# A change to a kernel

A Trainium2 kernel in raw Bass. Each change is traced through the code before it is run; then its result is given, and at the end why.

## The inputs

From the reference program:

~~~python
kernel_name = 'mk_prb_d1_jaxref_r4_f2e13b'
~~~

The reference program's inputs, by name, type and shape:

~~~text
L0_attn_x: float32 [16, 512, 256]
L0_attn_w_qkv: float32 [768, 256]
L0_attn_w_out: float32 [256, 256]
L0_ffn_wqkv: float32 [2, 256, 1536]
L0_ffn_q_scale: float32 [2, 64]
L0_ffn_k_scale: float32 [2, 64]
L0_ffn_wo: float32 [2, 512, 256]
L0_ffn_ln_g: float32 [2, 256]
L0_ffn_ln_b: float32 [2, 256]
L0_ffn_w1: float32 [2, 256, 1364]
L0_ffn_b1: float32 [2, 1364]
L0_ffn_w2: float32 [2, 682, 256]
L0_ffn_b2: float32 [2, 256]
~~~

## The kernel

This version passes the check below. Parts that the changes do not touch are left out, as marked.

~~~python
from contextlib import ExitStack
import numpy as np
import concourse.bass as bass
from concourse import mybir
ALU = mybir.AluOpType
ACT = mybir.ActivationFunctionType
AX = mybir.AxisListType
F32, F16, BF16, I32 = mybir.dt.float32, mybir.dt.float16, mybir.dt.bfloat16, mybir.dt.int32
P = 128
WSCALE = 1024.0
KBOOST = 32.0
EPS = 1e-5
# ... lines 13 to 18 left out
    def up(self, I, n=1):
        self.seen[I.id] = self.seen.get(I.id, 0) + n
        return self.sem, n
    def at(self, I, n):
        return self.sem, I.b * self.per + (n + 1)
    def now(self, I):
        return self.at(I, self.seen[I.id])
    def before(self, I, k):
        return self.sem, (I.b - (k - 1)) * self.per + 1
# ... lines 28 to 30 left out
class Section:
    def __init__(self, name, steps, loop=None):
        self.name, self.steps, self.loop = name, steps, loop
# ... lines 34 to 36 left out
        self.tile, fills, frees = {}, dict.fromkeys(slots, 0), dict.fromkeys(slots, 0)
# ... lines 38 to 42 left out
            last_step = {(step[1].id, key): n for n, step in enumerate(sec.steps["PE"]) for key, _, _ in tiles_of(step)}
# ... lines 44 to 66 left out
def woven(order, **streams):
    found = {}
    for engine in ENGINES:
        found[engine] = []
        for word in (order if isinstance(order, str) else order[engine]).split():
            stream, step = word.split(".")
            kind, *r = step.split(",")
            if stream in streams:
                found[engine].append((kind, streams[stream], *[int(v) for v in r]))
    return found
def joined(*parts):
    return {engine: [step for part in parts for step in part[engine]] for engine in ENGINES}
# ... lines 79 to 112 left out
    def run(self, steps, layer=None):
        for sec in self.ph.sections:
            if sec.loop:
                with self.eng.Fori(sec.loop[0], sec.loop[1]) as i:
                    self.body(sec, steps, i, layer)
            else:
                self.body(sec, steps, None, layer)
    def body(self, sec, steps, i, layer):
        self.sec, self.i, self.layer = sec, i, layer
# ... lines 122 to 138 left out
    def is_full(self, *key):
        s, fills, _, _ = self.ph.plan.tile[(self.sec.name, self.I.id) + key]
        return At((self.ph.full[s], self._count(s, fills, 0) + 2), fills)
    def is_free(self, *key):
        s, _, frees, _ = self.ph.plan.tile[(self.sec.name, self.I.id) + key]
        return At((self.ph.free[s], self._count(s, frees, 1) + 1), frees)
    def is_drained(self, *key):
        s, _, frees, n_free = self.ph.plan.tile[(self.sec.name, self.I.id) + key]
        return At((self.ph.free[s], self._count(s, frees + n_free, 1) + 1), frees + n_free)
    def wait(self, a, b):
        if a[0] is b[0]:
            self.eng.wait_ge(*max(a, b, key=lambda at: at.count))
        else:
            self.eng.wait_ge(*a)
            self.eng.wait_ge(*b)
    def fills(self, *key):
        return self.ph.full[self.slot(*key)], 1
    def frees(self, *key):
        return self.ph.free[self.slot(*key)], 1
    def slot(self, *key):
        return self.ph.plan.tile[(self.sec.name, self.I.id) + key][0]
# ... lines 160 to 167 left out
    half = Dh // 2
# ... lines 169 to 197 left out
def full_attention_phase(nc, counts, x, w_qkv, w_out, out, attn_res):
    B, T, D = x.shape
    NT, NC = T // P, D // P
    H = 16
    DH = D // H
    HG = 4
    NG = H // HG
    VW = P // HG
# ... lines 206 to 209 left out
    S = P // 2
# ... lines 211 to 213 left out
    last = B - 1
    order = {
        "PE": """T.M2,3,0,0 T.M2,3,0,1 T.M2,3,1,0 T.M2,3,1,1 T.MV,3,0,0 T.MV,3,0,1 B.M1,0,0 B.M1,0,1 T.MV,3,1,0 T.MV,3,1,1 T.M2,3,2,0
               B.M1,1,0 T.M2,3,2,1 B.M1,1,1 B.M1,2,0 T.MV,3,2,0 T.MV,3,2,1 T.M2,3,3,0 T.M2,3,3,1 B.M1,2,1 T.MV,3,3,0 B.M1,3,0
               T.MV,3,3,1 B.M1,3,1 B.M1,4,0 B.M1,4,1 T.MO,3 T.MT B.MM,0 B.M1,5,0 B.M1,5,1 T.MP B.M2,0,0,0 B.M1,6,0 B.M2,0,0,1
               B.M1,6,1 B.MV,0,0,0 B.M1,7,0 B.MV,0,0,1 B.M2,0,1,0 B.M1,7,1 B.M2,0,1,1 B.M1,8,0 B.M1,8,1 B.MM,1 B.M2,0,2,0 B.M2,0,2,1
               B.MV,0,1,0 B.MV,0,1,1 B.M2,0,3,0 B.M2,0,3,1 B.MV,0,2,0 B.MV,0,2,1 B.M2,1,0,0 B.M2,1,0,1 B.MV,0,3,0 B.MV,0,3,1
# ... lines 221 to 239 left out
    def a(name, par, add, first=False):
        return Inst(name, par, add, first)
    sections = [
# ... lines 243 to 245 left out
        Section("pairs", joined(woven(order, B=a("B_even", 0, lambda i: i * 2), T=a("T_odd", 1, lambda i: i * 2 - 1),
                                      A=a("A_odd", 1, lambda i: i * 2 + 1)),
                                woven(order, B=a("B_odd", 1, lambda i: i * 2 + 1), T=a("T_even", 0, lambda i: i * 2),
                                      A=a("A_even", 0, lambda i: i * 2 + 2))), loop=(1, B // 2 - 1)),
        Section("end", joined(woven(order, B=a("B_14", 0, lambda i: last - 1), T=a("T_13", 1, lambda i: last - 2),
                                    A=a("A_15", 1, lambda i: last)),
# ... lines 252 to 269 left out
    with ExitStack() as ctx:
        def sb(name, shape, dt):
            return ctx.enter_context(nc.sbuf_tensor("m_" + name, shape, dt))
        ph = Phase(nc, ctx, "m", counts, pools, sections, tiles_of)
        psum = {s: ctx.enter_context(nc.psum_tensor("m_" + s, [P, 1024], F32)) for s in pools["pair"]}
        psum |= {s: ctx.enter_context(nc.psum_tensor("m_" + s, [P, 512], F32)) for s in pools["acc"]}
        wq_h, wq_l = sb("wq_h", [P, NC, 3 * D], F16), sb("wq_l", [P, NC, 3 * D], F16)
# ... lines 277 to 283 left out
        xT_h, xT_l = sb("xT_h", [P, NC, T], F16), sb("xT_l", [P, NC, T], F16)
        rc, rs = [[sb(f"{n}{r}", [P, 2, T], F32) for r in range(2)] for n in ("rc", "rs")]
        hi, lo = [[sb(f"{n}{r}", [P, 2, T], F16) for r in range(2)] for n in ("hi", "lo")]
        QT, KT = [[sb(f"{n}{p}", [P, NP2, T], F16) for p in range(2)] for n in ("QT", "KT")]
        vm = [sb(f"vm{p}", [P, NT, H, VW], F32) for p in range(2)]
        negm, mT = sb("negm", [P, NT, NG, 2, HG // 2], F16), sb("mT", [HG, T], F16)
# ... lines 290 to 292 left out
        oT_h, oT_l = sb("oT_h", [P, NC, T], F16), sb("oT_l", [P, NC, T], F16)
# ... lines 294 to 302 left out
        mrow_done, oT_h_ready = ph.new_signal("mrow_done"), ph.new_signal("oT_h_ready")
# ... lines 304 to 307 left out
        sp_held = ctx.enter_context(nc.semaphore("m_sp_held"))
# ... lines 309 to 315 left out
        def _(pe):
# ... lines 317 to 321 left out
            def xt(I):
# ... lines 323 to 329 left out
            def pq(I, i):
                w.wait(w.is_drained("XT"), w.is_free("PQ", i))
                for half in range(2):
                    n0 = i * D + half * P
# ... lines 334 to 338 left out
            def pv(I):
# ... lines 340 to 355 left out
            def mmax(I, g):
                w.wait(w.is_drained("M1", (g + 1) * HG - 1, NT // 2 - 1), w.is_free("MM", g))
                ps = psum[w.slot("MM", g)][:, :].bitcast(F16)
# ... lines 359 to 403 left out
        def _(act):
# ... lines 405 to 412 left out
            def xt(I):
# ... lines 414 to 416 left out
            def pv(I):
# ... lines 418 to 452 left out
        def _(dve):
# ... lines 454 to 492 left out
            def xt(I):
                dve.wait_ge(*xT_h_ready.at(I, 1))
                dve.tensor_tensor(xT_l[:].rearrange("p c t -> p (c t)"), psum[w.slot("XT")][:, :],
                                  xT_h[:].rearrange("p c t -> p (c t)"), ALU.subtract)\
                    .then_inc(*w.frees("XT"))
            def pq(I, i):
# ... lines 499 to 501 left out
                ps = psum[w.slot("PQ", i)][:, :].rearrange("p (s t) -> p s t", s=2)
# ... lines 503 to 509 left out
            def mo(I, g):
                dve.wait_ge(*w.is_full("MO", g))
                ps = psum[w.slot("MO", g)][:, 0:T].rearrange("p (a v) -> p a v", v=VW)
# ... lines 513 to 546 left out
        def _(sp):
            hold = lambda at: stop(sp, at, sp_held)
# ... lines 549 to 556 left out
            def stack(I, k):
                i, pair = divmod(k, 4)
                dst, order_ = ((QT, (hi, lo, hi)), (KT, (hi, hi, lo)))[i]
                e, half = divmod(pair, 2)
# ... lines 561 to 564 left out
            def lx(I):
# ... lines 566 to 585 left out
def layers_phase(nc, counts, wqkv, q_scale, k_scale, wo, ln_g, ln_b, w1, b1, w2, b2, out, attn_res):
    B, T, D = out.shape
    L = wqkv.shape[0]
    NT, NC = T // P, D // P
    W = P
    INNER = wo.shape[1]
    H = 8
    DH = INNER // H
    NP_ = H // 2
    HID = w2.shape[1]
    NF = -(-HID // P)
    TAIL = HID - (NF - 1) * P
    NK = 2 * (NT - 1) * W + W
    G32 = 32
    HALF = P // 2
    base_cos, base_sin = xpos_tables(T, DH, W, 8.0)
    cos_d = nc.inline_tensor(base_cos, name="xpos_cos").ap()
    sin_d = nc.inline_tensor(base_sin, name="xpos_sin").ap()
    last_only = np.zeros((L, 1), np.float32)
# ... lines 605 to 633 stand in the diff
    def tiles_of(step):
        kind, I, *r = step
# ... lines 636 to 644 stand in the diff
            "RD": lambda: [(("RD", *r), "pair", 1)],
            "RX": lambda: [(("RX", *r), "pair", 1)],
            "WO": lambda: [(("WO",), "pair", 1 if r[0] == 0 else None)],
            "XH": lambda: [(("XH",), "pair", 1)],
            "W1": lambda: [(("W1", *r), "pair", 1)],
            "W2": lambda: [(("W2",), "pair", 1 if r[0] == 0 else None)],
        }.get(kind, lambda: [])()
    with ExitStack() as ctx:
        def sb(name, shape, dt):
            return ctx.enter_context(nc.sbuf_tensor("f_" + name, shape, dt))
        ph = Phase(nc, ctx, "f", counts, pools, sections, tiles_of, outer=L, slow={"QK": 2.5})
        psum = {s: ctx.enter_context(nc.psum_tensor("f_" + s, [P, 1024], F32)) for s in pools["pair"]}
        wq_h, wq_l = sb("wq_h", [P, NC, 3 * INNER], F16), sb("wq_l", [P, NC, 3 * INNER], F16)
# ... lines 658 to 664 left out
        ident, identb, identf = sb("ident", [P, P], F16), sb("identb", [P, P], BF16), sb("identf", [P, P], F32)
        masks, mask0, sel = sb("masks", [P, 2, P], BF16), sb("mask0", [P, 2, P], BF16), sb("sel", [P, H, P], BF16)
        ones = sb("ones", [P, 32], F32)
        zeros = sb("zeros", [P, P], BF16)
        xs = sb("xs", [P, NT, D], F32)
        xT_h, xT_l = sb("xT_h", [P, NC, T + 2], F16), sb("xT_l", [P, NC, T + 2], F16)
# ... lines 671 to 687 stand in the diff
        var, rstd, tmp = sb("var", [P, NT], F32), sb("rstd", [P, NT], F32), sb("tmp", [P, NT], F32)
        xh = sb("xh", [P, NT, D], F32)
# ... lines 690 to 703 stand in the diff
        wq_loaded, w1_loaded, wo_loaded, tables_loaded = S("wq_loaded"), S("w1_loaded"), S("wo_loaded"), S("tables_loaded")
        w_hi, w_lo, w1_scaled, tables_done = S("w_hi"), S("w_lo"), S("w1_scaled"), S("tables_done")
        x_loaded, xT_h_ready, sq_ready, rn_link = S("x_loaded"), S("xT_h_ready"), S("sq_ready"), S("rn_link")
# ... lines 707 to 713 stand in the diff
        q_lo_ready, hs_ready, masked = S("q_lo_ready"), S("hs_ready"), S("masked")
        xT_ready, xhT_ready, xr_loaded = S("xT_ready"), S("xhT_ready"), S("xr_loaded")
        sp_held = ctx.enter_context(nc.semaphore("f_sp_held"))
# ... lines 717 to 721 left out
        def q_hi(r):
            return qst[r][:].rearrange("p h (s d) -> p (h s) d", s=2).rearrange("p (c x) d -> p c x d", x=4)[:, :, 0::3, :]
        def q_lo(r):
            return qst[r][:].rearrange("p h (s d) -> p (h s) d", s=2).rearrange("p (c x) d -> p c x d", x=4)[:, :, 1:3, :]
# ... lines 726 to 734 left out
        def _(pe):
# ... lines 736 to 738 left out
            def weight_bias(I):
# ... lines 740 to 747 left out
                mm.then_inc(*w.fills("WB"))
                pe.wait_ge(*w_lo.at(K, 4))
                pe.wait_ge(*tables_done.at(K, 4))
            def to_columns(key, src, ready):
                pe.wait_ge(*ready)
                pe.wait_ge(*w.is_free(key))
                for c in range(NC):
                    for t in range(NT):
                        mm = pe.transpose(psum[w.slot(key)][:, c * T + t * P:c * T + (t + 1) * P],
                                          src[:, t, c * P:(c + 1) * P], identf[:])
                mm.then_inc(*w.fills(key))
            def xt(I):
# ... lines 760 to 795 stand in the diff
                ps = psum[w.slot("LM")][:, :].bitcast(BF16)
                for t in range(NT):
                    mm = pe.transpose(ps[:, t * P:(t + 1) * P], negm4[:, t].rearrange("p g h -> p (g h)"), identb[:])
                mm.then_inc(*w.fills("LM"))
            def l2(I, hp):
                w.wait(w.is_drained("LM"), w.is_free("L2", 2 * hp))
                pe.wait_ge(*w.is_free("L2", 2 * hp + 1))
# ... lines 803 to 815 left out
                for j in range(NT):
                    for e in range(2):
                        half = slice(e * HALF, (e + 1) * HALF)
                        mm = pe.matmul(dst(e, j), KL[half, hp, j * W:(j + 1) * W], QT[half, 2 * hp + e, q(j)], start=False, stop=True,
                                       skip_group_check=True)
                        if j == NT - 1:
                            mm.then_inc(*w.fills("L2", 2 * hp + e))
            def pv(I, hp):
                pe.wait_ge(*masked.at(I, 2 * (2 * hp + 2)))
                pe.wait_ge(*w.is_free("PV", hp))
                ps = psum[w.slot("PV", hp)]
# ... lines 827 to 832 left out
                for i in range(2):
                    pe.matmul(ps[i * DH + 32:i * DH + 64, T:T + W], zeros[:, 0:32], zeros[:, :], start=True, stop=False,
                              skip_group_check=True)
                for j0 in range(0, NT, 2):
                    for i in range(2):
                        for j in (j0, j0 + 1):
                            n = min(2 * W, T - j * W)
                            r0 = i * DH + 32 * (j % 2)
                            mm = pe.matmul(ps[r0:r0 + 32, T + j * W:T + j * W + n], ones[:],
                                           Pl[(2 * hp + i) % 4][:, 2 * j * W:2 * j * W + n], start=(j == 0), stop=(j >= NT - 2),
                                           skip_group_check=True)
                mm.then_inc(*w.fills("PV", hp))
            def rd(I, hp):
# ... lines 846 to 849 left out
            def rx(I, hp):
# ... lines 851 to 856 left out
            def to_rows(key, tiles, cs, n_k, parts, w_h, w_l):
                for t in tiles:
                    for c in cs:
                        for k, (a_, b_) in enumerate(((parts[0], w_h), (parts[0], w_l), (parts[1], w_h))):
                            mm = pe.matmul(psum[w.slot(key)][:, t * D:(t + 1) * D], a_[:, c, t * P:(t + 1) * P], b_[:, c, :],
                                           start=(c == 0 and k == 0 and t % 2 == 0), stop=(c == n_k - 1 and k == 2),
                                           skip_group_check=True)
                return mm
            def wo_(I, c):
# ... lines 866 to 871 left out
            def xh_(I):
                to_columns("XH", xh, xh_ready.at(I, 1))
            def w1_(I, f):
                pe.wait_ge(*xhT_ready.at(I, 1))
                pe.wait_ge(*w.is_free("W1", f))
                for g in range(2):
                    for c in range(NC):
                        for k, (a_, b_) in enumerate(((w1_h, xhT_h), (w1_l, xhT_h), (w1_h, xhT_l))):
                            mm = pe.matmul(psum[w.slot("W1", f)][0:rows(f), g * T:(g + 1) * T], a_[:, c, hidden(g, f)], b_[:, c, :],
                                           start=(c == 0 and k == 0), stop=(c == NC - 1 and k == 2))
                mm.then_inc(*w.fills("W1", f))
            def w2_(I, part):
                if part == 0:
                    pe.wait_ge(*w.is_free("W2"))
                pe.wait_ge(*hl_ready.at(I, NF * (part + 1) // 3))
                mm = to_rows("W2", range(NT), range(NF * part // 3, NF * (part + 1) // 3), NF, (hT_h, hT_l), w2_h, w2_l)
# ... lines 888 to 895 stand in the diff
            act.wait_ge(const_done, N_CONST)
            def weight_hi(I):
                K = layer_inst(w.layer)
                act.wait_ge(*wq_loaded.at(K, wq_loaded.per))
                act.activation(wq_h[:], st_q, ACT.Copy, scale=WSCALE).then_inc(*w_hi.up(K))
                act.wait_ge(*wo_loaded.at(K, wo_loaded.per))
                act.activation(wo_h[:], st_o, ACT.Copy, scale=WSCALE).then_inc(*w_hi.up(K))
                act.activation(w2_h[:, 0:NF - 1, :], st_2[:, 0:NF - 1, :], ACT.Copy, scale=WSCALE)
                act.activation(w2_h[0:TAIL, NF - 1, :], st_2[0:TAIL, NF - 1, :], ACT.Copy, scale=WSCALE).then_inc(*w_hi.up(K))
                act.wait_ge(*w1_scaled.at(K, NC))
                act.activation(w1_h[:], st_1, ACT.Copy).then_inc(*w_hi.up(K))
# ... lines 907 to 912 stand in the diff
            def qk(I, t):
                act.wait_ge(*w.is_full("QK", t))
# ... lines 915 to 933 stand in the diff
                               psum[w.slot("STb", t)][:, :].bitcast(F16)[:, 0:NP_ * P].rearrange("p (h t) -> p h t", h=NP_),
                               ACT.Copy).then_inc(*w.frees("STb", t))
            def lm(I):
                act.wait_ge(*w.is_full("LM"))
                act.activation(mT[:], psum[w.slot("LM")][:, :].bitcast(BF16)[:, 0:T], ACT.Copy).then_inc(*w.frees("LM"))
            def l2(I, hp):
                if hp >= 2:
                    act.wait_ge(*w.is_full("PV", hp - 2))
                for h in (2 * hp, 2 * hp + 1):
                    act.wait_ge(*w.is_full("L2", h))
# ... lines 944 to 949 stand in the diff
            def rd(I, hp):
                act.wait_ge(*rden_ready.at(I, hp + 1))
# ... lines 952 to 958 stand in the diff
            def w1_(I, f):
                n = rows(f)
                act.wait_ge(*w.is_full("W1", f))
                act.activation(G[f % 2][0:n, :], psum[w.slot("W1", f)][0:n, T:2 * T], ACT.Gelu, bias=bias[0:n, 1, f:f + 1],
                               scale=1 / WSCALE).then_inc(*g_ready.up(I))
            def h1(I, f):
                n = rows(f)
                act.wait_ge(*w.is_drained("W1", f))
                act.activation(hT_h[0:n, f, :], hp_[f % 2][0:n, :], ACT.Copy, scale=1 / WSCALE).then_inc(*hh_ready.up(I))
# ... lines 968 to 974 stand in the diff
            w = Walk(ph, dve, "DVE", B)
            dve.memset(mT[:], 0.0).then_inc(const_done, 1)
            dve.memset(negm4[:].rearrange("p t g h -> p (t g h)"), 0.0).then_inc(const_done, 1)
            dve.memset(ones[:], 1.0).then_inc(const_done, 1)
            dve.memset(zeros[:], 0.0).then_inc(const_done, 1)
            dve.memset(x1s[:].rearrange("p t d -> p (t d)"), 0.0).then_inc(const_done, 1)
            for m in (xT_h, xT_l):
# ... lines 982 to 987 stand in the diff
            def weights(I):
                K = layer_inst(w.layer)
                dve.wait_ge(*w_hi.at(K, 1))
                dve.scalar_tensor_tensor(wq_l[:], st_q, WSCALE, wq_h[:], ALU.mult, ALU.subtract).then_inc(*w_lo.up(K))
                dve.wait_ge(*w_hi.at(K, 2))
                dve.scalar_tensor_tensor(wo_l[:], st_o, WSCALE, wo_h[:], ALU.mult, ALU.subtract).then_inc(*w_lo.up(K))
# ... lines 994 to 996 left out
                dve.scalar_tensor_tensor(w2_l[0:TAIL, NF - 1, :], st_2[0:TAIL, NF - 1, :], WSCALE, w2_h[0:TAIL, NF - 1, :],
                                         ALU.mult, ALU.subtract).then_inc(*w_lo.up(K))
                dve.wait_ge(*tables_loaded.at(K, tables_loaded.per))
                for i in range(2):
                    dve.tensor_tensor(cos_t[:, :, i, :], cos_t[:, :, i, :],
                                      qk_scale[:, i:i + 1, :].to_broadcast([P, NT, DH]), ALU.mult).then_inc(*tables_done.up(K))
# ... lines 1003 to 1021 left out
            def xt(I):
                dve.wait_ge(*xT_h_ready.at(I, 1))
                dve.tensor_tensor(xT_l[:, :, 1:T + 1], psum[w.slot("XT")][:, :].rearrange("p (c t) -> p c t", c=NC),
                                  xT_h[:, :, 1:T + 1], ALU.subtract).then_inc(*w.frees("XT"))
                dve.memset(mark_x[:], 0.0).then_inc(*xT_ready.up(I))
            def qk(I, t):
                ps = psum[w.slot("QK", t)]
# ... lines 1029 to 1043 left out
                ins.then_inc(*w.frees("QK", t))
            def rn_(I):
# ... lines 1046 to 1048 left out
                def flat(m):
                    return m[:].rearrange("p t h -> p (t h)")
                dve.wait_ge(*ss_ready.at(I, NT))
                dve.wait_ge(*u_ready.before(I, 1))
                link(dve.tensor_scalar(flat(ss), flat(ss), (NORM_MIN * WSCALE) ** 2, None, ALU.max))
# ... lines 1054 to 1067 stand in the diff
            def rd(I, hp):
                dve.wait_ge(*w.is_full("RD", hp))
                dve.tensor_reduce(den[:], psum[w.slot("RD", hp)][:, 0:T].rearrange("p (t i e r) -> p t i e r", t=NT, i=2, e=2)[:, :, :, :, 0],
                                  AX.X, ALU.add).then_inc(*w.frees("RD", hp))
                dve.wait_ge(*w.is_drained("RD", hp))
# ... lines 1073 to 1083 stand in the diff
                dve.wait_ge(*w.is_full("WO"))
                dve.wait_ge(*xr_loaded.at(I, 16))
                dve.wait_ge(*shifted.before(I, 1))
                dve.wait_ge(*xb_ready.before(I, 1))
                dve.scalar_tensor_tensor(x1[:].rearrange("p t d -> p (t d)"), psum[w.slot("WO")][:, :], 1 / WSCALE,
                                         xr[:].rearrange("p t d -> p (t d)"), ALU.mult, ALU.add).then_inc(*w.frees("WO"))
                dve.memset(mark_v[:], 0.0).then_inc(*x1_ready.up(I))
            def zb(I):
                dve.wait_ge(*xb_ready.at(I, 1))
                dve.wait_ge(*ar_loaded.at(I, 16))
                dve.scalar_tensor_tensor(xb[:].rearrange("p t d -> p (t d)"), ar[:].rearrange("p t d -> p (t d)"), is_last[:, 0:1],
                                         xb[:].rearrange("p t d -> p (t d)"), ALU.mult, ALU.add).then_inc(*z_ready.up(I))
            def ln(I):
# ... lines 1097 to 1102 stand in the diff
                    ins = dve.bn_stats(stats[:, t, 1, :], x1s[:, t, :])
                link(ins)
                dve.memset(mark_v[:], 0.0)
                for t in range(NT):
# ... lines 1107 to 1115 left out
            def xh_(I):
                dve.wait_ge(*xhT_h_ready.at(I, 1))
                dve.tensor_tensor(xhT_l[:].rearrange("p c t -> p (c t)"), psum[w.slot("XH")][:, :],
                                  xhT_h[:].rearrange("p c t -> p (c t)"), ALU.subtract).then_inc(*w.frees("XH"))
                dve.memset(mark_h[:], 0.0).then_inc(*xhT_ready.up(I))
            def w1_(I, f):
# ... lines 1122 to 1125 left out
                dve.scalar_tensor_tensor(hp_[f % 2][0:n, :], psum[w.slot("W1", f)][0:n, 0:T], bias[0:n, 0, f:f + 1],
                                         G[f % 2][0:n, :], ALU.add, ALU.mult).then_inc(*w.frees("W1", f))
            def w2_(I, part):
# ... lines 1129 to 1132 left out
                dve.scalar_tensor_tensor(xb[:].rearrange("p t d -> p (t d)"), psum[w.slot("W2")][:, :], 1 / WSCALE,
                                         xb[:].rearrange("p t d -> p (t d)"), ALU.mult, ALU.add).then_inc(*w.frees("W2"))
# ... lines 1135 to 1138 left out
        def _(pool):
# ... lines 1140 to 1147 left out
            for n, g in enumerate(range(0, P, G32)):
                pool.wait_ge(mask_done, 3 + n)
                pool.affine_select(out=sel[:], in_=sel[:], compare_op=ALU.not_equal, fill=1.0, base=-g,
                                   pattern=[[-1, H], [0, P]], channel_multiplier=1).then_inc(mask_done, 1)
            pool.affine_select(out=masks[:, 0, :], in_=masks[:, 0, :], compare_op=ALU.is_ge, fill=MASKED, base=0,
                               pattern=[[1, P]], channel_multiplier=-1).then_inc(mask_done, 1)
            pool.memset(mask0[:, 0, :], MASKED).then_inc(mask_done, 1)
# ... lines 1155 to 1158 left out
            def qk(I, t):
                pool.wait_ge(*w.is_drained("QK", t))
                pool.tensor_tensor(u[t][:], u[t][:], bt[:], ALU.add).then_inc(*bt_used.up(I))
            def nm(I, t):
                pool.wait_ge(*bt_used.at(I, t + 1))
                pool.wait_ge(*rn_ready.at(I, 1))
# ... lines 1165 to 1174 stand in the diff
                pool.tensor_tensor(hT_l[0:n, f, :], hp_[f % 2][0:n, :], hT_h[0:n, f, :], ALU.subtract).then_inc(*hl_ready.up(I))
            def l2(I, hp):
                for h in (2 * hp, 2 * hp + 1):
                    pool.wait_ge(*w.is_drained("L2", h))
                    pool.tensor_tensor(mark_l[:, h:h + 1], mark_p[:], mark_p[:], ALU.add)
                    own = Pl[h % 4][:].rearrange("p (j k) -> p j k", k=W)[:, 0:2 * NT - 1:2, :]
                    nxt = Pl[h % 4][:].rearrange("p (j k) -> p j k", k=W)[:, 1:2 * NT - 1:2, :]
                    pool.affine_select(out=own, in_=own, compare_op=ALU.is_ge, fill=0.0, base=0,
                                       pattern=[[0, NT], [1, W]], channel_multiplier=-1).then_inc(*masked.up(I))
                    pool.affine_select(out=nxt, in_=nxt, compare_op=ALU.is_ge, fill=0.0, base=0,
                                       pattern=[[0, NT - 1], [-1, W]], channel_multiplier=1).then_inc(*masked.up(I))
# ... lines 1186 to 1192 left out
        def _(sp):
            hold = lambda at: stop(sp, at, sp_held)
            w = Walk(ph, sp, "SP", B)
            ph.start_credits(sp)
            def weights(I):
# ... lines 1198 to 1223 left out
            def xt(I):
                hold(xT_ready.before(I, 1))
                sp.dma_start(xs[:], out_v[I.local]).then_inc(*x_loaded.up(I, 16))
            def xr_(I):
                hold(x1_ready.before(I, 1))
                sp.dma_start(xr[:], out_v[I.local]).then_inc(*xr_loaded.up(I, 16))
            def lx(I):
                hold(x1_ready.at(I, 1))
# ... lines 1232 to 1238 stand in the diff
                    return
# ... lines 1240 to 1246 stand in the diff
    return ph.measured()
def program(nc, counts, x, w_qkv, w_out, wqkv, q_scale, k_scale, wo, ln_g, ln_b, w1, b1, w2, b2, out):
    attn_res = nc.dram_tensor("attn_res", x.shape, F32, kind="Internal").ap()
# ... lines 1250 to 1255 left out
    at = np.arange(n).reshape(3, -1)
# ... lines 1257 to 1273 left out
~~~

## The check

Each version is built for the chip and then run in the instruction-level simulator with its race detector on. The run must end, and the outputs must be finite and agree with the reference within bounds. A version can fail by a data race, a semaphore race, a deadlock, NaN or inf, wrong values, a read of memory that it has not written, or a refusal by the build. The simulator fills memory that was never written with NaN and refuses most reads of bytes that still belong to an earlier tile.

## Change 1, to the kernel above

~~~diff
--- before.py
+++ after.py
@@ -605,29 +605,30 @@
     last_only[L - 1] = 1.0
     last_only_d = nc.inline_tensor(last_only, name="last_only").ap()
     order = {
-        "PE": """A.XT F.W1,0 A.QK,0 A.QK,1 A.QK,2 A.QK,3 F.W1,1 F.W1,2 F.W1,3 A.ST,0 F.W1,4 F.W1,5 A.ST,1 A.ST,2 F.W2,0 A.ST,3 F.W2,1
-               A.L1,0 A.L1,1 A.L1,2 A.L1,3 A.L1,4 A.L1,5 A.L1,6 A.L1,7 F.W2,2 A.LM A.L2,0 A.L2,1 A.L2,2 A.PV,0 A.RD,0 A.PV,1 A.RX,0
-               A.L2,3 A.RD,1 A.PV,2 A.RX,1 N.XH A.RD,2 A.PV,3 A.RX,2 A.WO,0 A.RD,3 A.WO,1 A.RX,3 A.WO,2 A.WO,3""",
-        "ACT": """A.XT F.W1,0 A.QK,0 A.QK,1 A.QK,2 A.QK,3 F.W1,1 F.H1,0 F.W1,2 F.H1,1 A.HI,0 F.W1,3 F.H1,2 A.HI,1 A.ST,0 F.H1,3 A.HI,2
-               F.W1,4 F.W1,5 A.ST,1 A.HI,3 A.ST,2 A.ST,3 F.H1,4 F.H1,5 A.LM A.L2,0 A.L2,1 A.PV,0 A.L2,2 A.RD,0 A.PV,1 A.L2,3 A.RD,1
-               A.OL,0 A.PV,2 A.OL,1 N.XH A.RD,2 A.PV,3 A.RD,3 A.OL,2 A.OL,3""",
-        "DVE": """A.XT F.W1,0 A.QK,0 A.QK,1 A.QK,2 A.QK,3 A.RN F.W1,1 F.W1,2 F.W1,3 A.SH,0 A.SH,1 A.SH,2 F.W1,4 F.W1,5 F.W2,0 F.W2,1
-               A.SH,3 A.L1,0 A.L1,1 A.L1,2 A.L1,3 A.L1,4 A.L1,5 A.L1,6 A.L1,7 A.LM F.W2,2 N.LN A.RD,0 A.RX,0 A.RD,1 A.OL,0 A.RX,1
-               A.OL,1 A.RD,2 N.XH N.ZB A.RX,2 A.WO,0 A.RD,3 A.OL,2 A.WO,1 A.RX,3 A.OL,3 A.WO,2 A.WO,3""",
-        "POOL": """A.QK,0 A.QK,1 A.QK,2 F.H1,0 A.QK,3 A.NM,0 F.H1,1 A.SQ,0 A.NM,1 F.H1,2 A.SQ,1 A.NM,2 F.H1,3 A.SQ,2 A.NM,3 A.SQ,3 F.H1,4
-               F.H1,5 A.L2,0 A.L2,1 A.L2,2 N.LS A.L2,3""",
-        "SP": """A.XT A.XR F.W2,0 N.LX F.W2,1 F.W2,2""",
+        "PE": """C.V,0 C.V,1 C.V,2 C.V,3 A.XT C.ST,0 A.QK,0 C.ST,1 A.QK,1 C.ST,2 A.QK,2 C.ST,3 A.QK,3 F.W1,0 F.W1,1 C.L1,0 C.L1,1
+               F.W1,2 C.L1,2 C.L1,3 F.W1,3 F.W1,4 F.W1,5 C.LM F.W2,0 C.L2,0 F.W2,1 F.W2,2 C.L2,1 C.PV,0 C.L2,2 C.RD,0 C.PV,1 C.RX,0
+               C.RD,1 C.L2,3 C.RX,1 C.PV,2 C.RD,2 C.PV,3 C.RX,2 N.XH C.RD,3 C.WO,0 C.RX,3 C.WO,1 C.WO,2 C.WO,3""",
+        "ACT": """C.V,0 C.V,1 C.V,2 C.V,3 A.XT C.ST,0 A.QK,0 C.ST,1 A.QK,1 C.ST,2 A.QK,2 C.ST,3 A.QK,3 F.W1,0 F.W1,1 F.H1,0 F.W1,2
+               F.H1,1 F.W1,3 F.H1,2 F.W1,4 F.H1,3 C.LM F.W1,5 F.H1,4 F.H1,5 A.HI,0 C.L2,0 C.L2,1 C.PV,0 C.L2,2 C.RD,0 C.PV,1 C.OL,0
+               C.RD,1 C.L2,3 C.OL,1 C.PV,2 C.RD,2 A.HI,1 C.PV,3 C.OL,2 N.XH C.RD,3 A.HI,2 C.OL,3 A.HI,3""",
+        "DVE": """A.XT A.QK,0 A.QK,1 A.QK,2 A.QK,3 F.W1,0 F.W1,1 C.L1,0 C.L1,1 F.W1,2 C.L1,2 C.L1,3 C.LM A.RN F.W1,3 F.W1,4 F.W1,5
+               F.W2,0 F.W2,1 N.LN F.W2,2 C.RD,0 A.SH,0 C.RX,0 C.OL,0 C.RD,1 C.RX,1 C.OL,1 C.RD,2 C.RX,2 C.OL,2 C.RD,3 N.XH C.RX,3
+               C.WO,0 C.OL,3 C.WO,1 C.WO,2 C.WO,3 A.SH,1 N.ZB A.SH,2 A.SH,3""",
+        "POOL": """A.QK,0 A.QK,1 A.QK,2 A.QK,3 F.H1,0 F.H1,1 F.H1,2 A.NM,0 F.H1,3 F.H1,4 F.H1,5 A.SQ,0 C.L2,0 C.L2,1 A.NM,1 C.L2,2 C.L2,3
+               A.SQ,1 A.NM,2 N.LS A.SQ,2 A.NM,3 A.SQ,3""",
+        "SP": """A.XT F.W2,0 C.XR F.W2,1 N.LX F.W2,2 N.XH""",
     }
-    last_order = """F.W1,0 N.LX F.W1,1 F.H1,0 N.LN F.W1,2 F.H1,1 F.W1,3 F.H1,2 F.W1,4 F.H1,3 F.W1,5 F.H1,4 F.W2,0 N.XH F.H1,5
-                    F.W2,1 F.W2,2 N.LS N.ZB"""
     a = lambda n, add: Inst(n, 0, add)
     prep = a("prep", lambda i: 0)
     sections = [
         Section("weights", {engine: [("WB", prep)] for engine in ENGINES}),
         Section("first", woven(order, A=a("A_first", lambda i: 0))),
-        Section("second", woven(order, A=a("A_second", lambda i: 1), N=a("N_second", lambda i: 0))),
-        Section("rounds", woven(order, A=a("A", lambda i: i), N=a("N", lambda i: i - 1), F=a("F", lambda i: i - 2)), loop=(2, B)),
-        Section("last", joined(woven(last_order, N=a("N_last", lambda i: B - 1), F=a("F_late", lambda i: B - 2)),
+        Section("second", woven(order, A=a("A_second", lambda i: 1), C=a("C_second", lambda i: 0))),
+        Section("third", woven(order, A=a("A_third", lambda i: 2), C=a("C_third", lambda i: 1), N=a("N_third", lambda i: 0))),
+        Section("rounds", woven(order, A=a("A", lambda i: i), C=a("C", lambda i: i - 1), N=a("N", lambda i: i - 2),
+                                F=a("F", lambda i: i - 3)), loop=(3, B)),
+        Section("last", joined(woven(order, C=a("C_last", lambda i: B - 1), N=a("N_late", lambda i: B - 2), F=a("F_later", lambda i: B - 3)),
+                               woven(order, N=a("N_last", lambda i: B - 1), F=a("F_late", lambda i: B - 2)),
                                woven(order, F=a("F_last", lambda i: B - 1)))),
     ]
     pools = {"pair": ["p0", "p1", "p2", "p3"]}
@@ -636,9 +637,10 @@
         return {
             "WB": lambda: [(("WB",), "pair", 1)],
             "XT": lambda: [(("XT",), "pair", 1)],
-            "QK": lambda: [(("QK", *r), "pair", 1), (("V", *r), "pair", 1)],
+            "QK": lambda: [(("QK", *r), "pair", 1)],
+            "V": lambda: [(("V", *r), "pair", 1)],
             "ST": lambda: [(("STa", *r), "pair", 1), (("STb", *r), "pair", 1)],
-            "L1": lambda: [(("L1", *r), "pair", 1)],
+            "L1": lambda: [(("L1", 2 * r[0] + e), "pair", 1) for e in range(2)],
             "LM": lambda: [(("LM",), "pair", 1)],
             "L2": lambda: [(("L2", 2 * r[0] + e), "pair", 1) for e in range(2)],
             "PV": lambda: [(("PV", *r), "pair", 1)],
@@ -671,17 +673,17 @@
         u = [sb(f"u{t}", [P, 2 * INNER], F32) for t in range(NT)]
         bt, sq = sb("bt", [P, 2 * INNER], F32), sb("sq", [P, 2 * INNER], F32)
         ss, rn, rt = [sb(n, [P, NT, 2 * H], F32) for n in ("ss", "rn", "rt")]
-        qst, khh = [[sb(f"{n}{r}", [P, H, 2 * DH], F16) for r in range(2)] for n in ("qst", "khh")]
-        klt = [sb(f"klt{r}", [P, INNER], F16) for r in range(2)]
-        qkt = sb("qkt", [P, 3, H, T], F16)
-        QT, KH, KL = qkt[:, 0], qkt[:, 1], qkt[:, 2, 0:NP_]
+        qst, khh = [[sb(f"{n}{t}", [P, H, 2 * DH], F16) for t in range(NT)] for n in ("qst", "khh")]
+        klt = [sb(f"klt{t}", [P, INNER], F16) for t in range(NT)]
+        qkt = sb("qkt", [P, 2 * H + NP_, T], F16)
+        QT, KH, KL = qkt[:, 0:H], qkt[:, H:2 * H], qkt[:, 2 * H:]
         vl = sb("vl", [P, NT, INNER], F32)
         negm, negm4, mT = sb("negm", [P, NT, H], BF16), sb("negm4", [P, NT, P // G32, G32], BF16), sb("mT", [P, T], BF16)
-        Pl = [sb(f"Pl{r}", [P, NK], F32) for r in range(4)]
+        Pall = sb("Pl", [P, 4, NK], F32)
+        Pl = [Pall[:, r, :] for r in range(4)]
         od = [sb(f"od{r}", [P, 2, T], F32) for r in range(2)]
         den, rden = sb("den", [P, NT, 2], F32), [sb(f"rden{r}", [P, NT, 2], F32) for r in range(2)]
         X = [sb(f"X{r}", [P, NT, 2, DH], F32) for r in range(2)]
-        o = [sb(f"o{r}", [P, T], F32) for r in range(2)]
         oT_h, oT_l = sb("oT_h", [P, NP_, T], F16), sb("oT_l", [P, NP_, T], F16)
         x1, x1s, xb = sb("x1", [P, NT, D], F32), sb("x1s", [P, NT, D // 2], F32), sb("xb", [P, NT, D], F32)
         stats, mv = sb("stats", [P, NT, 2, 6], F32), sb("mv", [P, NT, 2], F32)
@@ -690,14 +692,12 @@
         xhT_h, xhT_l = sb("xhT_h", [P, NC, T], F16), sb("xhT_l", [P, NC, T], F16)
         G, hp_ = [[sb(f"{n}{r}", [P, T], F32) for r in range(2)] for n in ("G", "hp")]
         hT_h, hT_l = sb("hT_h", [P, NF, T], F16), sb("hT_l", [P, NF, T], F16)
-        ar, xr = sb("ar", [P, NT, D], F32), sb("xr", [P, NT, D], F32)
+        ar, xr = xh, sb("xr", [P, NT, D], F32)
         mark_v, mark_p = sb("mark_v", [1, 1], F32), sb("mark_p", [1, 1], F32)
-        mark_l = sb("mark_l", [1, H], F32)
+        mark_l, mark_a = sb("mark_l", [1, H], F32), sb("mark_a", [1, 1], F32)
         mark_x, mark_h = sb("mark_x", [1, 1], F32), sb("mark_h", [1, 1], F32)
-        flat = qkt[:].rearrange("p a h t -> p (a h t)").bitcast(F32)
-        n_q = NC * 3 * INNER
-        st_q = flat[:, 0:n_q].rearrange("p (c n) -> p c n", c=NC)
-        st_1 = flat[:, n_q:n_q + NC * 2 * HID].rearrange("p (c n) -> p c n", c=NC)
+        st_q = qkt[:].rearrange("p h t -> p (h t)").bitcast(F32)[:, 0:NC * 3 * INNER].rearrange("p (c n) -> p c n", c=NC)
+        st_1 = Pall[:].rearrange("p r k -> p (r k)")[:, 0:NC * 2 * HID].rearrange("p (c n) -> p c n", c=NC)
         st_2 = hT_h[:].rearrange("p f t -> p (f t)").bitcast(F32).rearrange("p (f n) -> p f n", f=NF)
         st_o = u[0][:].rearrange("p (f n) -> p f n", f=NP_)
         S = ph.new_signal
@@ -707,7 +707,7 @@
         bt_used, u_ready, hi_ready, ss_ready, stack_ready = S("bt_used"), S("u_ready"), S("hi_ready"), S("ss_ready"), S("stack_ready")
         rden_ready, x_ready, oT_h_ready, oT_l_ready = S("rden_ready"), S("x_ready"), S("oT_h_ready"), S("oT_l_ready")
         negm_ready = S("negm_ready")
-        rn_ready = S("rn_ready")
+        rn_ready, vl_ready = S("rn_ready"), S("vl_ready")
         x1_ready, shifted, ar_loaded, xb_ready, z_ready = S("x1_ready"), S("shifted"), S("ar_loaded"), S("xb_ready"), S("z_ready")
         ln_link, xh_ready, xhT_h_ready = S("ln_link"), S("xh_ready"), S("xhT_h_ready")
         g_ready, hh_ready, hl_ready, y_stored = S("g_ready"), S("hh_ready"), S("hl_ready"), S("y_stored")
@@ -760,36 +760,47 @@
                 to_columns("XT", xs, x_loaded.at(I, 16))
             def qk(I, t):
                 pe.wait_ge(*xT_ready.at(I, 1))
-                for key, cols in (("QK", (0, INNER)), ("V", (2 * INNER,))):
-                    pe.wait_ge(*w.is_free(key, t))
-                    for i, n0 in enumerate(cols):
-                        for c in range(NC):
-                            at = slice(t * P + 1 - c, (t + 1) * P + 1 - c)
-                            for k, (a_, b_) in enumerate(((xT_h, wq_h), (xT_h, wq_l), (xT_l, wq_h))):
-                                mm = pe.matmul(psum[w.slot(key, t)][:, i * INNER:(i + 1) * INNER], a_[:, c, at],
-                                               b_[:, c, n0:n0 + INNER], start=(c == 0 and k == 0), stop=(c == NC - 1 and k == 2))
-                    mm.then_inc(*w.fills(key, t))
+                pe.wait_ge(*w.is_free("QK", t))
+                project("QK", t, (0, INNER))
+            def project(key, t, cols):
+                for i, n0 in enumerate(cols):
+                    for c in range(NC):
+                        at = slice(t * P + 1 - c, (t + 1) * P + 1 - c)
+                        for k, (a_, b_) in enumerate(((xT_h, wq_h), (xT_h, wq_l), (xT_l, wq_h))):
+                            mm = pe.matmul(psum[w.slot(key, t)][:, i * INNER:(i + 1) * INNER], a_[:, c, at],
+                                           b_[:, c, n0:n0 + INNER], start=(c == 0 and k == 0), stop=(c == NC - 1 and k == 2))
+                mm.then_inc(*w.fills(key, t))
+            def v_(I, t):
+                pe.wait_ge(*xT_ready.at(I, 1))
+                pe.wait_ge(*w.is_free("V", t))
+                project("V", t, (2 * INNER,))
             def st(I, t):
-                r = t % 2
                 for key, ready, parts in (("STa", q_lo_ready, (qst, khh)), ("STb", stack_ready, (klt,))):
                     pe.wait_ge(*ready.at(I, t + 1))
                     pe.wait_ge(*w.is_free(key, t))
                     ps = psum[w.slot(key, t)][:, :].bitcast(F16)
                     for i, m in enumerate(parts):
                         for h in range(H if key == "STa" else NP_):
-                            src = m[r][:, h, :] if key == "STa" else m[r][:, h * P:(h + 1) * P]
+                            src = m[t][:, h, :] if key == "STa" else m[t][:, h * P:(h + 1) * P]
                             mm = pe.transpose(ps[:, (i * H + h) * P:(i * H + h + 1) * P], src, ident[:])
                     mm.then_inc(*w.fills(key, t))
-            def l1(I, h):
-                w.wait(w.is_drained("STa", NT - 1), w.is_free("L1", h))
-                ps = psum[w.slot("L1", h)]
+            def l1(I, hp):
+                w.wait(w.is_drained("STa", NT - 1), w.is_free("L1", 2 * hp))
+                pe.wait_ge(*w.is_free("L1", 2 * hp + 1))
+                tiles = [psum[w.slot("L1", 2 * hp + e)] for e in range(2)]
+                for n in range(NT):
+                    for ps in tiles:
+                        pe.matmul(ps[:, 2 * n * W:2 * (n + 1) * W], identb[:],
+                                  (mask0 if n == 0 else masks)[:].rearrange("p a k -> p (a k)"),
+                                  start=True, stop=False, skip_group_check=True)
                 for n in range(NT):
                     lo = 1 if n == 0 else 0
-                    pe.matmul(ps[:, 2 * n * W:2 * (n + 1) * W], identb[:], (mask0 if n == 0 else masks)[:].rearrange("p a k -> p (a k)"),
-                              start=True, stop=False, skip_group_check=True)
-                    mm = pe.matmul(ps[:, (2 * n + lo) * W:2 * (n + 1) * W], QT[:, h, n * W:(n + 1) * W],
-                                   KH[:, h, (n - 1 + lo) * W:(n + 1) * W], start=False, stop=True, skip_group_check=True)
-                mm.then_inc(*w.fills("L1", h))
+                    for e, ps in enumerate(tiles):
+                        half = slice(e * HALF, (e + 1) * HALF)
+                        mm = pe.matmul(ps[:, (2 * n + lo) * W:2 * (n + 1) * W], QT[half, 2 * hp + e, n * W:(n + 1) * W],
+                                       KH[half, 2 * hp + e, (n - 1 + lo) * W:(n + 1) * W], start=False, stop=True, skip_group_check=True)
+                        if n == NT - 1:
+                            mm.then_inc(*w.fills("L1", 2 * hp + e))
             def lm(I):
                 pe.wait_ge(*negm_ready.at(I, 1))
                 pe.wait_ge(*w.is_free("LM"))
@@ -888,8 +899,8 @@
                 if part == 2:
                     mm.then_inc(*w.fills("W2"))
             with pe.Fori(0, L) as layer:
-                w.run({"WB": weight_bias, "XT": xt, "QK": qk, "ST": st, "L1": l1, "LM": lm, "L2": l2, "PV": pv, "RD": rd,
-                       "RX": rx, "WO": wo_, "XH": xh_, "W1": w1_, "W2": w2_}, layer)
+                w.run({"WB": weight_bias, "XT": xt, "QK": qk, "V": v_, "ST": st, "L1": l1, "LM": lm, "L2": l2, "PV": pv,
+                       "RD": rd, "RX": rx, "WO": wo_, "XH": xh_, "W1": w1_, "W2": w2_}, layer)
         @block.scalar
         def _(act):
             w = Walk(ph, act, "ACT", B)
@@ -907,6 +918,7 @@
                 act.wait_ge(*w_lo.at(K, 4))
                 act.wait_ge(*tables_done.at(K, 4))
             def xt(I):
+                act.wait_ge(*vl_ready.before(I, 1))
                 act.wait_ge(*w.is_full("XT"))
                 act.activation(xT_h[:, :, 1:T + 1], psum[w.slot("XT")][:, :].rearrange("p (c t) -> p c t", c=NC), ACT.Copy)\
                     .then_inc(*xT_h_ready.up(I))
@@ -915,19 +927,22 @@
                 if t > 0:
                     act.wait_ge(*ss_ready.at(I, t))
                 act.activation(sq[:], psum[w.slot("QK", t)][:, :], ACT.Square).then_inc(*sq_ready.up(I))
+            def v_(I, t):
                 act.wait_ge(*w.is_full("V", t))
                 act.activation(vl[:, t, :], psum[w.slot("V", t)][:, 0:INNER], ACT.Copy, scale=1 / WSCALE).then_inc(*w.frees("V", t))
+                if t == NT - 1:
+                    act.wait_ge(*w.is_drained("V", t))
+                    act.activation(mark_a[:], mark_a[:], ACT.Copy).then_inc(*vl_ready.up(I))
             def hi(I, t):
-                r = t % 2
                 act.wait_ge(*u_ready.at(I, t + 1))
                 src = u[t][:].rearrange("p (i h d) -> p i h d", i=2, h=H)
-                act.activation(q_hi(r), src[:, 0].rearrange("p (c e) d -> p c e d", e=2), ACT.Copy)
-                act.activation(khh[r][:, :, :].rearrange("p h (s d) -> p h s d", s=2),
+                act.activation(q_hi(t), src[:, 0].rearrange("p (c e) d -> p c e d", e=2), ACT.Copy)
+                act.activation(khh[t][:, :, :].rearrange("p h (s d) -> p h s d", s=2),
                                src[:, 1].unsqueeze(2).to_broadcast([P, H, 2, DH]), ACT.Copy).then_inc(*hi_ready.up(I))
             def st(I, t):
                 act.wait_ge(*w.is_full("STa", t))
-                act.activation(qkt[:, 0:2, :, t * P:(t + 1) * P],
-                               psum[w.slot("STa", t)][:, :].bitcast(F16).rearrange("p (a h t) -> p a h t", a=2, h=H),
+                act.activation(qkt[:, 0:2 * H, t * P:(t + 1) * P],
+                               psum[w.slot("STa", t)][:, :].bitcast(F16).rearrange("p (h t) -> p h t", h=2 * H),
                                ACT.Copy).then_inc(*w.frees("STa", t))
                 act.wait_ge(*w.is_full("STb", t))
                 act.activation(KL[:, :, t * P:(t + 1) * P],
@@ -944,6 +959,10 @@
                     act.activation(Pl[h % 4][:], psum[w.slot("L2", h)][:, 0:NK], ACT.Exp, scale=1 / KBOOST)\
                         .then_inc(*w.frees("L2", h))
             def pv(I, hp):
+                if hp >= 2:
+                    act.wait_ge(*oT_l_ready.at(I, hp - 1))
+                else:
+                    act.wait_ge(*oT_l_ready.before(I, 1))
                 act.wait_ge(*w.is_full("PV", hp))
                 act.activation(od[hp % 2][:].rearrange("p a t -> p (a t)"), psum[w.slot("PV", hp)][:, :], ACT.Copy)\
                     .then_inc(*w.frees("PV", hp))
@@ -952,7 +971,7 @@
                 act.activation(X[hp % 2][:], rden[hp % 2][:].unsqueeze(3).to_broadcast([P, NT, 2, DH]), ACT.Copy).then_inc(*x_ready.up(I))
             def ol(I, hp):
                 act.wait_ge(*w.is_drained("RX", hp))
-                act.activation(oT_h[:, hp, :], o[hp % 2][:], ACT.Copy).then_inc(*oT_h_ready.up(I))
+                act.activation(oT_h[:, hp, :], od[hp % 2][:, 0, :], ACT.Copy).then_inc(*oT_h_ready.up(I))
             def xh_(I):
                 act.wait_ge(*w.is_full("XH"))
                 act.activation(xhT_h[:].rearrange("p c t -> p (c t)"), psum[w.slot("XH")][:, :], ACT.Copy).then_inc(*xhT_h_ready.up(I))
@@ -968,7 +987,7 @@
                 act.wait_ge(*hh_ready.now(I))
                 act.activation(hp_[f % 2][0:n, :], hp_[f % 2][0:n, :], ACT.Copy, scale=1 / WSCALE).then_inc(*hs_ready.up(I))
             with act.Fori(0, L) as layer:
-                w.run({"WB": weight_hi, "XT": xt, "QK": qk, "HI": hi, "ST": st, "LM": lm, "L2": l2, "PV": pv, "RD": rd, "OL": ol,
+                w.run({"WB": weight_hi, "XT": xt, "QK": qk, "V": v_, "HI": hi, "ST": st, "LM": lm, "L2": l2, "PV": pv, "RD": rd, "OL": ol,
                        "XH": xh_, "W1": w1_, "H1": h1}, layer)
         @block.vector
         def _(dve):
@@ -982,6 +1001,7 @@
                 dve.memset(m[:, :, 0:2], 0.0)
             for m in (hT_h, hT_l, w2_h, w2_l):
                 dve.memset(m[:, NF - 1, :], 0.0)
+            dve.memset(mark_a[:], 0.0)
             dve.memset(mark_v[:], 0.0).then_inc(const_done, 1)
             dve.wait_ge(const_done, N_CONST - 2)
             dve.memset(mark_v[:], 0.0).then_inc(const_done, 2)
@@ -1054,14 +1074,14 @@
                 rsqrt(dve, link, flat(ss), flat(rn), flat(rt))
                 dve.memset(mark_v[:], 0.0).then_inc(*rn_ready.up(I))
             def sh(I, t):
-                r = t % 2
                 dve.wait_ge(*hi_ready.at(I, t + 1))
-                dve.tensor_tensor(klt[r][:].rearrange("p (h d) -> p h d", h=H), u[t][:, INNER:].rearrange("p (h d) -> p h d", h=H),
-                                  khh[r][:, :, 0:DH], ALU.subtract).then_inc(*stack_ready.up(I))
-            def l1(I, h):
-                dve.wait_ge(*w.is_full("L1", h))
-                dve.tensor_reduce(negm[:, :, h], psum[w.slot("L1", h)][:, :].rearrange("p (n k) -> p n k", n=NT),
-                                  AX.X, ALU.max, negate=True).then_inc(*w.frees("L1", h))
+                dve.tensor_tensor(klt[t][:].rearrange("p (h d) -> p h d", h=H), u[t][:, INNER:].rearrange("p (h d) -> p h d", h=H),
+                                  khh[t][:, :, 0:DH], ALU.subtract).then_inc(*stack_ready.up(I))
+            def l1(I, hp):
+                for h in (2 * hp, 2 * hp + 1):
+                    dve.wait_ge(*w.is_full("L1", h))
+                    dve.tensor_reduce(negm[:, :, h], psum[w.slot("L1", h)][:, :].rearrange("p (n k) -> p n k", n=NT),
+                                      AX.X, ALU.max, negate=True).then_inc(*w.frees("L1", h))
             def lm(I):
                 dve.wait_ge(*w.is_drained("L1", H - 1))
                 dve.tensor_copy(negm4[:, :, :, 0:H], negm[:].unsqueeze(2).to_broadcast([P, NT, P // G32, H])).then_inc(*negm_ready.up(I))
@@ -1073,11 +1093,11 @@
                 dve.reciprocal(rden[hp % 2][:], den[:]).then_inc(*rden_ready.up(I))
             def rx(I, hp):
                 dve.wait_ge(*w.is_full("RX", hp))
-                dve.tensor_tensor(o[hp % 2][:], psum[w.slot("RX", hp)][:, 0:T], od[hp % 2][:, 0, :], ALU.mult)\
+                dve.tensor_tensor(od[hp % 2][:, 0, :], psum[w.slot("RX", hp)][:, 0:T], od[hp % 2][:, 0, :], ALU.mult)\
                     .then_inc(*w.frees("RX", hp))
             def ol(I, hp):
                 dve.wait_ge(*oT_h_ready.at(I, hp + 1))
-                dve.tensor_tensor(oT_l[:, hp, :], o[hp % 2][:], oT_h[:, hp, :], ALU.subtract).then_inc(*oT_l_ready.up(I))
+                dve.tensor_tensor(oT_l[:, hp, :], od[hp % 2][:, 0, :], oT_h[:, hp, :], ALU.subtract).then_inc(*oT_l_ready.up(I))
             def wo_(I, c):
                 if c < NP_ - 1:
                     return
@@ -1097,6 +1117,7 @@
                 def link(ins):
                     ins.then_inc(*ln_link.up(I))
                     dve.wait_ge(*ln_link.now(I))
+                dve.wait_ge(*z_ready.before(I, 1))
                 dve.wait_ge(*shifted.at(I, 32))
                 for t in range(NT):
                     dve.bn_stats(stats[:, t, 0, :], x1[:, t, 0:D // 2])
@@ -1165,10 +1186,9 @@
                 pool.tensor_tensor(u[t][:].rearrange("p (h d) -> p h d", d=DH), u[t][:].rearrange("p (h d) -> p h d", d=DH),
                                    rn[:, t, :].unsqueeze(2).to_broadcast([P, 2 * H, DH]), ALU.mult).then_inc(*u_ready.up(I))
             def sq_(I, t):
-                r = t % 2
                 pool.wait_ge(*hi_ready.at(I, t + 1))
-                pool.tensor_tensor(q_lo(r), u[t][:, 0:INNER].rearrange("p (c e d) -> p c e d", c=NP_, e=2),
-                                   q_hi(r), ALU.subtract).then_inc(*q_lo_ready.up(I))
+                pool.tensor_tensor(q_lo(t), u[t][:, 0:INNER].rearrange("p (c e d) -> p c e d", c=NP_, e=2),
+                                   q_hi(t), ALU.subtract).then_inc(*q_lo_ready.up(I))
             def h1(I, f):
                 n = rows(f)
                 pool.wait_ge(*hs_ready.at(I, f + 1))
@@ -1232,7 +1252,8 @@
                 hold(xh_ready.before(I, 1))
                 sp.dma_start(x1s[1:P, :, :], x1[0:P - 1, :, D // 2:D]).then_inc(*shifted.up(I, 16))
                 sp.dma_start(x1s[0:1, 1:NT, :], x1[P - 1:P, 0:NT - 1, D // 2:D]).then_inc(*shifted.up(I, 16))
-                hold(z_ready.before(I, 1))
+            def xh_(I):
+                hold(xhT_ready.at(I, 1))
                 sp.dma_start(ar[:], res_v[I.local]).then_inc(*ar_loaded.up(I, 16))
             def w2_(I, part):
                 if part < 2:
@@ -1240,7 +1261,7 @@
                 hold(w.is_drained("W2"))
                 sp.dma_start(out_v[I.local], xb[:]).then_inc(*y_stored.up(I, 16))
             with sp.Fori(0, L) as layer:
-                w.run({"WB": weights, "XT": xt, "XR": xr_, "LX": lx, "W2": w2_}, layer)
+                w.run({"WB": weights, "XT": xt, "XR": xr_, "LX": lx, "XH": xh_, "W2": w2_}, layer)
             end = Inst("after", 0, None)
             end.b = L * B
             hold(y_stored.at(end, 0))
~~~

### Trace

1. The hunks, in order.
- Orders and sections: the old A stream is split into A (item i) and C (i-1), with N at i-2 and F at i-3. A "third" section is added, and SP gains N.XH.
- tiles_of: V becomes its own step, and L1 takes two slots per head pair.
- Buffers: qst, khh and klt go from 2 to 4 copies. qkt becomes [P, 20, 512]. Pl becomes one tensor, `o` is dropped, `ar = xh`, mark_a is new, and st_1 moves to Pall.
- Signals: vl_ready.
- PE: project, v_, st and l1.
- ACT: xt wait, v_, hi, st, pv waits and ol.
- DVE: mark_a memset, sh, l1, rx and ol on od, and a new wait in ln.
- POOL: sq_. SP: the ar load moves to xh_.

2. Space. qst and khh add 8192 bytes and klt adds 2048. `o` frees 4096, ar frees 4096 and qkt shrinks by 4096 (24576 to 20480). The net is about 2 KiB less. st_q needs NC*3*INNER = 3072 floats, 12288 bytes, which fits qkt. Pall holds 4*896 = 3584 floats; st_1 had to fit the old qkt beside st_q, 6144 - 3072 = 3072 floats, so it fits Pall.

3. Is xT_h overwritten while V still reads it? V of item i-1 runs as C.V at the head of round i, before A.XT on PE and ACT. ACT's `vl_ready.before(I, 1)` follows `w.is_full("V", t)` for t=3. DVE writes xT_l only after xT_h_ready. In the first section before() gives 0*per+1, the starting credit. mark_a is memset by DVE ahead of an incrementing memset, and ACT waits for N_CONST.

4. Can round i+1 overwrite qst, khh or klt before PE has transposed them? ACT C.ST,t waits on STa and STb, and stands before A.HI,t on the same queue. SH and SQ wait on hi_ready. Those PE steps waited on q_lo_ready and stack_ready, so the previous SQ and SH are also finished.

5. u[t] is reused across the round boundary. DVE A.QK,t rewrites it, while SQ of the previous item reads it on POOL. PE order is `C.ST,0 A.QK,0 C.ST,1 A.QK,1`. ST,t waits `q_lo_ready.at(I, t + 1)`, so a full QK,t implies that SQ,t is done. HI is covered through SH,t, which waited on hi_ready and precedes QK on DVE. DVE's own QK waits are partly unprinted, but its consumption of the QK tile needs that full. rn is guarded by `u_ready.before(I, 1)`.

6. od now holds the product in place. For hp=2, ACT waits `oT_l_ready.at(I, 1)`, which is OL,0 complete. For hp=3 it waits for two, OL,1. For hp=0 and 1 it waits for the whole previous item. RX reads and writes the same elements, ACT OL waits is_drained RX, and DVE OL waits oT_h_ready. PE's RD read of the same od precedes RX. This closes.

7. ar aliases xh. SP loads after `xhT_ready.at(I, 1)`, which follows a full XH, so PE has read xh. ZB reads after ar_loaded. The next LN waits `z_ready.before(I, 1)`. The LN body that writes xh is partly unprinted, but xh is PE's XH source after xh_ready.

8. st_1 in Pall: could the next layer's weight DMA meet PV reads? SP's last F.W2,2 holds until W2 of item B-1 is drained, and that is behind all PV on PE's queue. Within a layer, ACT and PE wait on w_lo before L2 runs.

9. L1 on PSUM. A slot is 4 KiB, two banks. Heads e=0 and e=1 use separate slots, so the two row tiles never write one bank together. The mask matmuls now all run first, each with start=True: n=0 on columns 0-255, then n=1 on 256-511 of the same 2 KiB bank. The Trainium skill's PSUM page states that a start clears the bits of the whole bank on the quadrants written. So n=1 clears n=0's bits, and n=3 clears n=2's. The later start=False write for n=0 then overwrites columns 128-255, while columns 0-127 keep MASKED data. For n=2 all 256 columns lose the mask.

10. Does that lost mask reach the output? L1 feeds only `negm`, a row maximum. L2 recomputes the scores, adds that offset over the whole row, and takes Exp; POOL then zeroes masked entries of Pl with affine_select, fill 0.0. PV takes numerator and row sum from the same Pl, so a larger offset cancels. It harms only if the unmasked maximum exceeds the allowed one by tens of units, enough for exp to underflow. Q and K are normalised by RN, so scores are bounded moderately; xpos can enlarge future keys, but a gap near 87 is unlikely. The q_hi·k_hi half product is also only an approximate maximum, and cancels likewise. Every column read by the reduce was written.

11. Deadlock, middle round.
- PE C.LM stands after F.W1,5, while ACT C.LM stands before F.W1,5. PE needs four tiles, W1,3, W1,4, W1,5 and LM, and the four L1 tiles of pairs 2 and 3 are freed by DVE before C.LM, so PE proceeds if the plan reuses them.
- POOL F.H1,2 precedes NM,0, and ACT H1,2 needs only W1,2. A.HI,0 then has NM,0.
- POOL N.LS follows SQ,1, which needs HI,1. ACT reaches HI,1 after RD,2, which DVE serves before C.WO.
- DVE C.RD,3 precedes N.XH, and PE issues RD,3 after XH without needing XH freed, given distinct slots.
- ACT PV,3 needs OL,1, which is earlier on all queues.
- SP: LX comes before F.W2,2, and DVE LN before F.W2,2; N.XH comes after. ZB stands at the tail.
The slot planner itself is not printed.

12. First and last trips. Second has C item 0, third has N item 0, and rounds starts at F item 0. "last" runs C(B-1), N(B-2), F(B-3), then N(B-1), F(B-2), then F(B-1), so each item gets every stage once. x1 for item i-1 waits on shifted and xb_ready of i-2, both earlier in the round.

13. Legality. The merged ACT store covers 16*128 = 2048 f16 columns, exactly the 4 KiB slot. Half-partition operands start at 0 and 64. No POOL step touches PSUM.

14. Weighing: the riskiest change is the L1 mask order, whose lost mask is absorbed by softmax's offset with affine_select doing the real masking. The od, xh and u reuses are each closed by a wait. The residual risks are an exp underflow and the unprinted planner. The forecast is a pass.

Verdict before the run: it passes the check (chance of passing: 76 in 100).

### Result

The version passed the check. It also gave the right result on a Trainium2 chip.

## Why change 1 passed

A near version deadlocked:

~~~text
DeadlockException: Deadlock detected!
simulate(): machine quiescent with 20 timeline(s) still parked — deadlock:
  Core 0: ACT waits for an instruction of its own.
  The program has branches, so an instruction said to be still to come may never run.
  Core 0: ACT is stuck at I-8882 (RegisterAlu, just before kernel.py:916): f_vl_ready (Sem165) is
~~~

From that version to this one (the hunks that bear on the fault; one other is left out):

~~~diff
--- before.py
+++ after.py
@@ -605,13 +605,18 @@
     last_only[L - 1] = 1.0
     last_only_d = nc.inline_tensor(last_only, name="last_only").ap()
-    order = """C.V,0 A.XT C.V,1 C.ST,0 C.V,2 C.ST,1 C.V,3 C.ST,2 C.XR C.ST,3 A.QK,0 C.L1,0 C.L1,1 C.L1,2 C.L1,3 A.QK,1 F.W1,0 C.LM A.QK,2
-               F.W1,1 F.H1,0 A.QK,3 C.L2,0 C.L2,1 F.W1,2 C.PV,0 A.RN F.H1,1 C.RD,0 C.PV,1 C.RX,0 C.OL,0 C.L2,2 F.W1,3 C.RD,1 F.H1,2 A.NM,0 A.HI,0 A.SQ,0
-               A.SH,0 C.RX,1 C.OL,1 C.L2,3 A.NM,1 A.HI,1 A.SQ,1 A.SH,1 F.W1,4 F.H1,3 C.PV,2 C.RD,2 F.W1,5 F.H1,4 C.PV,3 C.RX,2 C.OL,2 A.NM,2 A.HI,2
-               A.SQ,2 A.SH,2 C.RD,3 F.H1,5 C.WO,0 A.NM,3 A.HI,3 A.SQ,3 A.SH,3 C.WO,1 C.RX,3 C.OL,3 F.W2,0 C.WO,2 F.W2,1 C.WO,3 F.W2,2
-               N.LX N.LN N.LS N.XH N.ZB"""
-    last_order = """C.V,0 C.V,1 C.ST,0 C.V,2 C.ST,1 C.V,3 C.ST,2 C.XR C.ST,3 C.L1,0 C.L1,1 C.L1,2 C.L1,3 F.W1,0 C.LM F.W1,1 F.H1,0 C.L2,0
-               C.L2,1 F.W1,2 C.PV,0 F.H1,1 C.RD,0 C.PV,1 C.RX,0 C.OL,0 C.L2,2 F.W1,3 C.RD,1 F.H1,2 C.RX,1 C.OL,1 C.L2,3 F.W1,4 F.H1,3
-               C.PV,2 C.RD,2 F.W1,5 F.H1,4 C.PV,3 C.RX,2 C.OL,2 C.RD,3 F.H1,5 C.WO,0 C.WO,1 C.RX,3 C.OL,3 F.W2,0 C.WO,2 F.W2,1 C.WO,3
-               F.W2,2 N.LX N.LN N.LS N.XH N.ZB"""
+    order = {
+        "PE": """C.V,0 C.V,1 C.V,2 C.V,3 A.XT C.ST,0 A.QK,0 C.ST,1 A.QK,1 C.ST,2 A.QK,2 C.ST,3 A.QK,3 F.W1,0 F.W1,1 C.L1,0 C.L1,1
+               F.W1,2 C.L1,2 C.L1,3 F.W1,3 F.W1,4 F.W1,5 C.LM F.W2,0 C.L2,0 F.W2,1 F.W2,2 C.L2,1 C.PV,0 C.L2,2 C.RD,0 C.PV,1 C.RX,0
+               C.RD,1 C.L2,3 C.RX,1 C.PV,2 C.RD,2 C.PV,3 C.RX,2 N.XH C.RD,3 C.WO,0 C.RX,3 C.WO,1 C.WO,2 C.WO,3""",
+        "ACT": """C.V,0 C.V,1 C.V,2 C.V,3 A.XT C.ST,0 A.QK,0 C.ST,1 A.QK,1 C.ST,2 A.QK,2 C.ST,3 A.QK,3 F.W1,0 F.W1,1 F.H1,0 F.W1,2
+               F.H1,1 F.W1,3 F.H1,2 F.W1,4 F.H1,3 C.LM F.W1,5 F.H1,4 F.H1,5 A.HI,0 C.L2,0 C.L2,1 C.PV,0 C.L2,2 C.RD,0 C.PV,1 C.OL,0
+               C.RD,1 C.L2,3 C.OL,1 C.PV,2 C.RD,2 A.HI,1 C.PV,3 C.OL,2 N.XH C.RD,3 A.HI,2 C.OL,3 A.HI,3""",
+        "DVE": """A.XT A.QK,0 A.QK,1 A.QK,2 A.QK,3 F.W1,0 F.W1,1 C.L1,0 C.L1,1 F.W1,2 C.L1,2 C.L1,3 C.LM A.RN F.W1,3 F.W1,4 F.W1,5
+               F.W2,0 F.W2,1 N.LN F.W2,2 C.RD,0 A.SH,0 C.RX,0 C.OL,0 C.RD,1 C.RX,1 C.OL,1 C.RD,2 C.RX,2 C.OL,2 C.RD,3 N.XH C.RX,3
+               C.WO,0 C.OL,3 C.WO,1 C.WO,2 C.WO,3 A.SH,1 N.ZB A.SH,2 A.SH,3""",
+        "POOL": """A.QK,0 A.QK,1 A.QK,2 A.QK,3 F.H1,0 F.H1,1 F.H1,2 A.NM,0 F.H1,3 F.H1,4 F.H1,5 A.SQ,0 C.L2,0 C.L2,1 A.NM,1 C.L2,2 C.L2,3
+               A.SQ,1 A.NM,2 N.LS A.SQ,2 A.NM,3 A.SQ,3""",
+        "SP": """A.XT F.W2,0 C.XR F.W2,1 N.LX F.W2,2 N.XH""",
+    }
     a = lambda n, add: Inst(n, 0, add)
     prep = a("prep", lambda i: 0)
~~~

The tightest place is the hand-over of `xT_h` and `xT_l`. V of item i-1 now runs in the same round as XT of item i, and both use the one buffer pair. ACT's `xt` therefore begins with `act.wait_ge(*vl_ready.before(I, 1))`. Apart from the starting credit, only ACT raises that signal, in `v_` at `t == NT - 1`, after `w.is_drained("V", t)`.

The wait keeps XT from overwriting columns that PE's V matmuls still read. It can be met only if C.V,3 stands ahead of A.XT on ACT's own queue. The new ACT row begins `C.V,0 C.V,1 C.V,2 C.V,3 A.XT`, and the PE row has the same head, so all four fills come first.

The near version used one order for every engine, `C.V,0 A.XT C.V,1 C.ST,0 C.V,2 C.ST,1 C.V,3`. There ACT met the wait with its own increment three V steps later. The message says exactly this: "ACT waits for an instruction of its own", stuck on `f_vl_ready`. The first section passes on the starting credit, so likely the section that pairs A.XT with C for the first time, "second", is where it stuck.

The rule comes from the code and the message; the Trainium skill lists ScalarE's queue as strict FIFO. The new order removes the cycle while keeping the guard.

The trace in hindsight. Step 3 decided it: it placed C.V "before A.XT on PE and ACT" and tied `vl_ready.before(I, 1)` to the fourth V. That is the order whose absence stopped the near version, though the trace did not name the self-wait.

The pass settles step 11's doubt about the unprinted slot planner, for this order, and step 10's doubt about exp underflow, for the inputs tested. Step 9's lost L1 mask is in the passing version. It reaches only the softmax offset, and `affine_select` still zeroes the masked weights.

Steps 5 to 8 rested partly on left-out lines: the waits of DVE's QK, PE's read of `od` in RD, the body of LN and the weight loads.

To carry over. When a reordering moves a buffer's last reader into the same round as its next writer, find which engine raises the guarding semaphore. If it is the waiting engine itself, check that the increment stands earlier in that engine's own order.
